# Four separate buffers for the scaled attention output, regrouped output scaling and adding on the vector engine, and a new matmul order for the final half image

A Trainium2 kernel in raw Bass, reviewed for correctness before it was run.

## The reference

~~~python
import numpy as np
import jax
import jax.numpy as jnp
def _softmax(x, axis=-1):
    return jax.nn.softmax(x, axis=axis)
def _gelu(x):
    return jax.nn.gelu(x, approximate=True)
def _silu(x):
    return jax.nn.silu(x)
def _sigmoid(x):
    return jax.nn.sigmoid(x)
def _layernorm(x, axis=-1, eps=1e-5):
    m = jnp.mean(x, axis=axis, keepdims=True)
    v = jnp.var(x, axis=axis, keepdims=True)
    return (x - m) / jnp.sqrt(v + eps)
def _scatter_add(tgt, idx, src, axis=0):
    return tgt.at[idx].add(src)
def _segment_sum(src, seg, n):
    return jax.ops.segment_sum(src, seg, n)
kernel_name = 'mk_conv_seq_d1_conv_nchw512_abba49'
def setup_inputs(seed: int = 0):
    np.random.seed(seed)
    _w = jnp.asarray
    def _rec_inputs():
        import jax
        import jax.numpy as jnp
        _gk = jax.random.key(seed)
        x = 7.22e-05 + 1 * jax.random.normal(jax.random.fold_in(_gk, 1), (16, 512, 32, 32), jnp.float32)
        return x
    x = _rec_inputs()
    def _L0_conv_setup():
        import jax, jax.numpy as jnp
        import numpy as np
        import math
        B, C, H, W = (16, 512, 32, 32)
        GROUPS = 32
        EPS = 1e-05
        def group_norm(x, w, b):
            Bx, Cx, Hx, Wx = x.shape
            xg = x.reshape(Bx, GROUPS, Cx // GROUPS, Hx, Wx)
            mean = xg.mean(axis=(2, 3, 4), keepdims=True)
            var = xg.var(axis=(2, 3, 4), keepdims=True)
            xg = (xg - mean) * jax.lax.rsqrt(var + EPS)
            xn = xg.reshape(Bx, Cx, Hx, Wx)
            return xn * w[None, :, None, None] + b[None, :, None, None]
        key = jax.random.key(seed)
        ks = jax.random.split(key, 4)
        x = jax.random.normal(ks[0], (B, C, H, W), dtype=jnp.float32)
        gn_w = jnp.ones((C,), dtype=jnp.float32)
        gn_b = jnp.zeros((C,), dtype=jnp.float32)
        qkv_w = jax.random.normal(ks[1], (3 * C, C), dtype=jnp.float32) * (1.0 / math.sqrt(C))
        qkv_b = jnp.zeros((3 * C,), dtype=jnp.float32)
        out_w = jax.random.normal(ks[2], (C, C), dtype=jnp.float32) * (1.0 / math.sqrt(C))
        out_b = jnp.zeros((C,), dtype=jnp.float32)
        return {'x': x, 'gn_w': gn_w, 'gn_b': gn_b, 'qkv_w': qkv_w, 'qkv_b': qkv_b, 'out_w': out_w, 'out_b': out_b}
    _L0_conv_all = _L0_conv_setup()
    _L0_conv_in = {k: v for k, v in _L0_conv_all.items() if k in ('gn_w', 'gn_b', 'qkv_w', 'qkv_b', 'out_w', 'out_b', )}
    del _L0_conv_all
    return {
        "x": x,
        "L0_conv_gn_w": _L0_conv_in["gn_w"],
        "L0_conv_gn_b": _L0_conv_in["gn_b"],
        "L0_conv_qkv_w": _L0_conv_in["qkv_w"],
        "L0_conv_qkv_b": _L0_conv_in["qkv_b"],
        "L0_conv_out_w": _L0_conv_in["out_w"],
        "L0_conv_out_b": _L0_conv_in["out_b"],
    }
def reference(x, L0_conv_gn_w, L0_conv_gn_b, L0_conv_qkv_w, L0_conv_qkv_b, L0_conv_out_w, L0_conv_out_b):
    import jax
    import jax.numpy as jnp
    def _L0_conv_ref(x, gn_w, gn_b, qkv_w, qkv_b, out_w, out_b):
        import jax, jax.numpy as jnp
        import numpy as np
        import math
        B, C, H, W = (16, 512, 32, 32)
        GROUPS = 32
        EPS = 1e-05
        def group_norm(x, w, b):
            Bx, Cx, Hx, Wx = x.shape
            xg = x.reshape(Bx, GROUPS, Cx // GROUPS, Hx, Wx)
            mean = xg.mean(axis=(2, 3, 4), keepdims=True)
            var = xg.var(axis=(2, 3, 4), keepdims=True)
            xg = (xg - mean) * jax.lax.rsqrt(var + EPS)
            xn = xg.reshape(Bx, Cx, Hx, Wx)
            return xn * w[None, :, None, None] + b[None, :, None, None]
        Bx, Cx, Hx, Wx = x.shape
        N = Hx * Wx
        h = group_norm(x, gn_w, gn_b)
        hf = h.reshape(Bx, Cx, N)
        qkv = jnp.einsum('oc,bcn->bon', qkv_w, hf) + qkv_b[None, :, None]
        q, k, v = jnp.split(qkv, 3, axis=1)
        q = q.transpose(0, 2, 1)
        v = v.transpose(0, 2, 1)
        scale = 1.0 / math.sqrt(Cx)
        attn = jnp.einsum('bnc,bcm->bnm', q, k) * scale
        attn = jax.nn.softmax(attn, axis=-1)
        o = jnp.einsum('bnm,bmc->bnc', attn, v)
        o = o.transpose(0, 2, 1)
        o = jnp.einsum('oc,bcn->bon', out_w, o) + out_b[None, :, None]
        return x + o.reshape(Bx, Cx, Hx, Wx)
    def _gn(v, G=32, eps=1e-5):
        B_, C_, H_, W_ = v.shape
        g = v.reshape(B_, G, C_ // G, H_, W_)
        m = jnp.mean(g, axis=(2, 3, 4), keepdims=True)
        s = jnp.var(g, axis=(2, 3, 4), keepdims=True)
        return ((g - m) / jnp.sqrt(s + eps)).reshape(v.shape)
    def _ln_c(v, eps=1e-6):
        m = jnp.mean(v, axis=1, keepdims=True)
        s = jnp.var(v, axis=1, keepdims=True)
        return (v - m) / jnp.sqrt(s + eps)
    def _ln_t(v, eps=1e-5):
        m = jnp.mean(v, axis=-1, keepdims=True)
        s = jnp.var(v, axis=-1, keepdims=True)
        return (v - m) / jnp.sqrt(s + eps)
    def _to_tokens(v):
        B_, C_, H_, W_ = v.shape
        return v.reshape(B_, C_, H_ * W_).transpose(0, 2, 1)
    def _from_tokens(t, like):
        B_, C_, H_, W_ = like.shape
        return t.transpose(0, 2, 1).reshape(B_, C_, H_, W_)
    x = _L0_conv_ref(x, L0_conv_gn_w, L0_conv_gn_b, L0_conv_qkv_w, L0_conv_qkv_b, L0_conv_out_w, L0_conv_out_b)
    return x
_drawn_inputs = setup_inputs
def setup_inputs(seed=0):
    import zlib
    import numpy as np
    out = dict(_drawn_inputs(seed))
    spreads = {'L0_conv_gn_w': (1.0, 0.6),
     'L0_conv_gn_b': (0.0, 0.1),
     'L0_conv_qkv_b': (0.0, 0.1),
     'L0_conv_out_b': (0.0, 0.1)}
    factors = {}
    for name, (base, spread) in spreads.items():
        noise = np.random.default_rng([zlib.crc32(name.encode()), seed]).standard_normal(out[name].shape)
        drawn = base * np.exp(spread * noise) if base else spread * noise
        out[name] = jnp.asarray(drawn.astype(out[name].dtype))
    for name, factor in factors.items():
        out[name] = (out[name] * factor).astype(out[name].dtype)
    return out
~~~

## The kernel before

This version passed the check below.

~~~python
from contextlib import ExitStack
import numpy as np
import concourse.bass as bass
from concourse import mybir
FP32 = mybir.dt.float32
FP32R = mybir.dt.float32r
BF16 = mybir.dt.bfloat16
ALU = mybir.AluOpType
ACT = mybir.ActivationFunctionType
AX = mybir.AxisListType
P = 128
B, C, H, W = 16, 512, 32, 32
N = H * W
GROUPS = 32
EPS = 1e-5
SCALE = 1.0 / float(C) ** 0.5
CT = C // P
MT = N // P
HALF = 512
NB = N // HALF
RING = 3
UNITS = NB * CT + MT + NB * MT
DMA = 16
T0 = 0
S0 = T0 + NB * CT
V0 = S0 + MT
S1 = V0 + MT
SCORES = (S0, S1)
BQ, BK, BV, GW, GB, BO = (CT * i for i in range(6))
def attention_kernel(nc, x, wq, wk, wv, wo_t, cols, block_avg, out):
    x_v = x.rearrange("b (k p) n -> b p k n", p=P)
    out_v = out.rearrange("b (k p) n -> b p k n", p=P)
    w_v = [[w.rearrange("(k p) n -> p k n", p=P) for w in pair] for pair in ((wk, wq), (wv, wo_t))]
    ctx = ExitStack()
    with ctx:
        def sb(name, shape, dt=FP32):
            return ctx.enter_context(nc.sbuf_tensor(name, shape, dt))
        def ps(name, shape):
            return ctx.enter_context(nc.psum_tensor(name, shape, FP32))
        def sem(name):
            return ctx.enter_context(nc.semaphore(name))
        xs = sb("xs", [P, 2, CT, N])
        h_hi, h_lo = (sb(f"h_{s}", [P, CT, N], FP32R) for s in ("hi", "lo"))
        t_hi, t_lo = (sb(f"t_{s}", [P, CT, N], FP32R) for s in ("hi", "lo"))
        v_hi, v_lo = (sb(f"v_{s}", [P, MT, C], FP32R) for s in ("hi", "lo"))
        p_hi, p_lo = (sb(f"p_{s}", [P, MT, HALF], FP32R) for s in ("hi", "lo"))
        g_hi, g_lo = (sb(f"g_{s}", [P, CT, C], FP32R) for s in ("hi", "lo"))
        u_hi, u_lo = (sb(f"u_{s}", [P, CT, C], FP32R) for s in ("hi", "lo"))
        stage = sb("stage", [P, MT + 1, HALF])
        colpart = sb("colpart", [P, HALF])
        colall = sb("colall", [P, HALF])
        inv = sb("inv", [P, HALF])
        scaled = sb("scaled", [P, 2, HALF])
        col = sb("col", [P, 6 * CT])
        avg = sb("avg", [P, P])
        ones, ones_bf = sb("ones", [P, 1]), sb("ones_bf", [P, 1], BF16)
        stats = sb("stats", [P, CT, NB, 6])
        mv = sb("mv", [P, CT, 2])
        gmean, dmean, spread, veps, rstd, h_scale, shift, h_bias, minus_half = (
            sb(n, [P, CT]) for n in ("gmean", "dmean", "spread", "veps", "rstd", "h_scale", "shift", "h_bias",
                                     "minus_half"))
        keybias = sb("keybias", [P, MT])
        t_bias, k_dir, out_bias = (sb(n, [P, CT]) for n in ("t_bias", "k_dir", "out_bias"))
        bb, bb_sum, bqk = sb("bb", [P, CT]), sb("bb_sum", [P, 1]), sb("bqk", [P, 1])
        ring = ps("ring", [P, RING, HALF])
        av = ps("av", [P, CT, HALF])
        small = ps("small", [P, HALF])
        ps_keybias = small[:, 0:MT]
        ps_mean, ps_var, ps_kd, ps_tb, ps_ob = (small[:, c:c + CT] for c in (16, 24, 32, 40, 48))
        raw = xs[:, 1, :, :].rearrange("p k n -> p (k n)").rearrange("p (k w n) -> p k w n", k=CT, w=2)
        w_hi, w_lo = (p_hi, v_hi), (p_lo, v_lo)
        product_hi, product_lo = (g_hi, u_hi), (g_lo, u_lo)
        product_bank = ([ring[:, 0, :], ring[:, 1, :], ring[:, 2, :], av[:, 0, :]],
                        [av[:, 1, :], av[:, 2, :], av[:, 3, :], av[:, 0, :]])
        product_order = (3, 0, 1, 2)
        h_full = [stage[:, 2 * q:2 * q + 2, :].rearrange("p a n -> p (a n)") for q in range(2)]
        first_full = h_full + [xs[:, 1, 0, :], xs[:, 1, 1, :]]
        h_dot = stage[:, 4:6, :].rearrange("p a n -> p (a n)")
        dot_part = [stage[:, 6 + i, :].bitcast(BF16) for i in range(3)]
        weighted = [scaled[:, 0, :], scaled[:, 1, :], inv[:, :]]
        scaled_at = [scaled[:, 0, :], scaled[:, 1, :], colpart[:, :]]
        s_col = sem("cols_loaded")
        s_w = [[sem(f"weights{w}_loaded{k}") for k in range(CT)] for w in range(2)]
        s_first = [sem(f"first_image_loaded{k}") for k in range(CT)]
        s_x = [sem(f"x_loaded{i}") for i in range(2)]
        s_stored = [sem(f"stored{i}") for i in range(2)]
        s_ones = sem("ones_set")
        s_half = sem("minus_half_set")
        s_whi = sem("weights_hi_done")
        s_wlo = [sem(f"weights{w}_lo_done") for w in range(2)]
        s_weighted = [sem(f"rows_weighted{v}") for v in range(3)]
        s_chunk = [None] + [sem(f"chunk_weighted{v}") for v in (1, 2)]
        s_prod = sem("weight_product_done")
        s_prod_hi, s_prod_lo = sem("product_hi_done"), sem("product_lo_done")
        s_bb, s_bqk = sem("bias_dot_step"), sem("bias_dot_done")
        s_vec = sem("weight_vector_done")
        s_vec_sb = sem("weight_vectors_copied")
        s_unit = sem("unit_done")
        s_kb = sem("keybias_summed")
        s_kbc = sem("keybias_copied")
        s_mean, s_var = sem("group_mean_done"), sem("group_var_done")
        s_pused = sem("p_tile_used")
        s_bank = sem("av_bank_done")
        s_thi, s_tlo = sem("t_hi_done"), sem("t_lo_done")
        s_vhi, s_vlo = sem("v_hi_done"), sem("v_lo_done")
        s_copied = sem("scores_copied")
        s_sub = sem("max_subtracted")
        s_exp = sem("exp_done")
        s_phi, s_plo = sem("p_hi_done"), sem("p_lo_done")
        s_maxh, s_maxp = sem("max_first_tiles"), sem("max_by_partition")
        s_sumh, s_sump = sem("sum_first_tiles"), sem("sum_by_partition")
        s_maxall, s_sumall = sem("max_all"), sem("sum_all")
        s_inv = sem("inverse_done")
        s_scaled, s_result = sem("output_scaled"), sem("result_done")
        s_stats, s_aggr = sem("stats_done"), sem("channel_stats_done")
        s_norm = sem("norm_step")
        s_rstd = sem("rstd_done")
        s_hf, s_hhi, s_hlo = sem("h_full_done"), sem("h_hi_done"), sem("h_lo_done")
        s_hdot = sem("h_dot_step")
        s_dpart = [sem(f"dot_part{i}_done") for i in range(3)]
        s_drest = sem("dot_rest_done")
        s_carrier = sem("wait_carrier")
        NORM = 8
        def lone_wait(eng, sem, count):
            eng.wait_ge(sem, count)
            eng.sem_inc(s_carrier, 1)
        block = ctx.enter_context(nc.Block())
        @block.sync
        def _(sp):
            def load_weights(w, k):
                for i in range(2):
                    sp.dma_start(raw[:, k, i, :], w_v[w][i][:, k, :]).then_inc(s_w[w][k], DMA)
            load_weights(0, 0)
            sp.dma_start(col[:, :], cols).then_inc(s_col, DMA)
            sp.dma_start(avg[:, :], block_avg).then_inc(s_col, DMA)
            for k in range(1, CT):
                load_weights(0, k)
            for k in range(CT):
                sp.dma_start(xs[:, 0, k, :], x_v[0, :, k, :]).then_inc(s_first[k], DMA)
            for k in range(CT):
                sp.wait_ge(s_wlo[0], k + 1)
                sp.wait_ge(s_weighted[0], k + 1)
                sp.wait_ge(s_weighted[1], k + 1)
                load_weights(1, k)
            sp.wait_ge(s_wlo[1], CT)
            sp.wait_ge(s_weighted[2], CT)
            sp.wait_ge(s_hlo, CT)
            sp.wait_ge(s_hdot, CT)
            sp.dma_start(xs[:, 1, :, :], x_v[1]).then_inc(s_x[1], DMA)
            def image(b, par, load, last=False):
                for nb in range(NB):
                    if last and nb == NB - 1:
                        for c in range(CT):
                            sp.wait_ge(s_result, b * (2 * CT) + CT * nb + c + 1)
                            sp.dma_start(out_v[b, :, c, nb * HALF:(nb + 1) * HALF],
                                         xs[:, par, c, nb * HALF:(nb + 1) * HALF]).then_inc(s_stored[par], DMA)
                        continue
                    sp.wait_ge(s_result, b * (2 * CT) + CT * (nb + 1))
                    sp.dma_start(out_v[b, :, :, nb * HALF:(nb + 1) * HALF],
                                 xs[:, par, :, nb * HALF:(nb + 1) * HALF]).then_inc(s_stored[par], DMA)
                if load:
                    sp.wait_ge(s_stored[par], (b - par) * DMA + 2 * DMA)
                    sp.dma_start(xs[:, par, :, :], x_v[b + 2]).then_inc(s_x[par], DMA)
            with sp.Fori(0, B - 3, 2) as b:
                image(b, 0, True)
                image(b + 1, 1, True)
            image(B - 2, 0, False)
            image(B - 1, 1, False, last=True)
            sp.wait_ge(s_stored[0], B // 2 * 2 * DMA)
            sp.wait_ge(s_stored[1], (B // 2 * 2 - 1 + CT) * DMA)
        @block.tensor
        def _(pe):
            def three(ps_out, st_hi, st_lo, m_hi, m_lo, first, last):
                nc.tensor.matmul(ps_out, st_hi, m_hi, start=first, stop=False)
                nc.tensor.matmul(ps_out, st_hi, m_lo, start=False, stop=False)
                return nc.tensor.matmul(ps_out, st_lo, m_hi, start=False, stop=last)
            def unit(j, stat, mov):
                for k in range(CT):
                    a = three(ring[:, j % RING, :], *stat(k), *mov(k), k == 0, k == CT - 1)
                a.then_inc(s_unit, 1)
            def weight_product(w, k, during={}):
                pe.wait_ge(s_wlo[w], k + 1)
                for i in range(CT):
                    if i in during:
                        during[i]()
                    if w and k == 0 and i == CT - 1:
                        pe.wait_ge(s_prod_lo, 1)
                    cs = slice(i * P, (i + 1) * P)
                    a = three(product_bank[w][i], w_hi[w][:, 2 * k, cs], w_lo[w][:, 2 * k, cs],
                              w_hi[w][:, 2 * k + 1, :], w_lo[w][:, 2 * k + 1, :], k == 0, k == CT - 1)
                    if k == CT - 1:
                        a.then_inc(s_prod, 1)
            def weight_vector(v, dst):
                pe.wait_ge(s_weighted[v], CT)
                for i in range(CT):
                    a = nc.tensor.matmul(dst[:, i:i + 1], weighted[v][:, i * P:(i + 1) * P], ones[:, :],
                                         start=True, stop=True)
                a.then_inc(s_vec, 1)
            def group_mean(n):
                pe.wait_ge(s_aggr, n * CT + CT)
                nc.tensor.matmul(ps_mean, avg[:, :], mv[:, :, 0], start=True, stop=True).then_inc(s_mean, 1)
            def group_var(n):
                pe.wait_ge(s_norm, n * NORM + 4)
                nc.tensor.matmul(ps_var, avg[:, :], spread[:, :], start=True, stop=True).then_inc(s_var, 1)
            for k in range(CT):
                weight_product(0, k)
            pe.wait_ge(s_ones, 2)
            weight_vector(0, ps_kd)
            weight_vector(1, ps_tb)
            def first_mean():
                pe.wait_ge(s_vec_sb, 2)
                pe.wait_ge(s_col, 2 * DMA)
                group_mean(0)
            weight_product(1, 0, {1: first_mean, 3: lambda: group_var(0)})
            weight_product(1, 1)
            weight_product(1, 2)
            pe.wait_ge(s_norm, 5)
            weight_vector(2, ps_ob)
            weight_product(1, 3)
            pe.wait_ge(s_vec_sb, 3)
            pe.wait_ge(s_prod_lo, CT)
            def output_half(b, nb, during={}):
                for m in range(MT):
                    if m in during:
                        during[m]()
                    pe.wait_ge(s_plo, b * (2 * MT) + MT * nb + m + 1)
                    for c in range(CT):
                        if nb == 1 and m == 0:
                            pe.wait_ge(s_scaled, b * (2 * CT) + c + 1)
                        cs = slice(c * P, (c + 1) * P)
                        a = three(av[:, c, :], v_hi[:, m, cs], v_lo[:, m, cs], p_hi[:, m, :], p_lo[:, m, :],
                                  m == 0, m == MT - 1)
                        if m == MT - 1:
                            a.then_inc(s_bank, 1)
                    if nb == 0 and m < MT - 1:
                        a.then_inc(s_pused, 1)
            def image(b, more):
                pe.wait_ge(s_hlo, b * CT + CT)
                for j in range(NB * CT):
                    half, i = j // CT, j % CT
                    if j >= RING:
                        pe.wait_ge(s_tlo, b * 8 + j - RING + 1)
                    unit(T0 + j,
                         lambda k: (g_hi[:, k, i * P:(i + 1) * P], g_lo[:, k, i * P:(i + 1) * P]),
                         lambda k: (h_hi[:, k, half * HALF:(half + 1) * HALF],
                                    h_lo[:, k, half * HALF:(half + 1) * HALF]))
                    if j == CT + 1:
                        for part in range(3):
                            pe.wait_ge(s_dpart[part], b + 1)
                        for m in range(MT):
                            for part in range(3):
                                a = nc.tensor.matmul(ps_keybias[:, m:m + 1], dot_part[part][:, m * P:(m + 1) * P],
                                                     ones_bf[:, :], start=part == 0, stop=part == 2)
                        a.then_inc(s_kb, 1)
                def scores(nb):
                    for m in range(MT):
                        j = SCORES[nb] + m
                        if nb == 0 and m in (0, CT):
                            pe.wait_ge(s_tlo, b * 8 + m + CT)
                        if nb == 0 and m < RING:
                            pe.wait_ge(s_tlo, b * 8 + 8 - RING + m + 1)
                        elif nb == 1 and m < RING:
                            pe.wait_ge(s_vlo, b * 8 + 8 - RING + m + 1)
                        else:
                            pe.wait_ge(s_copied, b * (2 * MT) + MT * nb + m - RING + 1)
                        unit(j,
                             lambda k: (t_hi[:, k, m * P:(m + 1) * P], t_lo[:, k, m * P:(m + 1) * P]),
                             lambda k: (h_hi[:, k, nb * HALF:(nb + 1) * HALF],
                                        h_lo[:, k, nb * HALF:(nb + 1) * HALF]))
                scores(0)
                pe.wait_ge(s_prod_lo, 2 * CT)
                for m in range(MT):
                    if m < RING:
                        pe.wait_ge(s_copied, b * (2 * MT) + MT - RING + m + 1)
                    else:
                        pe.wait_ge(s_vlo, b * 8 + m - RING + 1)
                    unit(V0 + m,
                         lambda k: (h_hi[:, k, m * P:(m + 1) * P], h_lo[:, k, m * P:(m + 1) * P]),
                         lambda k: (u_hi[:, k, :], u_lo[:, k, :]))
                scores(1)
                pe.wait_ge(s_vlo, b * 8 + 8)
                output_half(b, 0, {2: lambda: group_mean(b + 1), 4: lambda: group_var(b + 1)} if more else {})
                output_half(b, 1)
            with pe.Fori(0, B - 1) as b:
                image(b, True)
            image(B - 1, False)
        @block.scalar
        def _(act):
            def part_hi(out, ps_in, bias=0.0):
                return nc.scalar.activation(out, ps_in, ACT.Identity, bias=bias)
            def weight_part(w, k):
                act.wait_ge(s_w[w][k], 2 * DMA)
                nc.scalar.activation(w_hi[w][:, 2 * k:2 * k + 2, :], raw[:, k, :, :], ACT.Copy).then_inc(s_whi, 1)
            def product_part(w, i):
                act.wait_ge(s_prod, w * CT + i + 1)
                part_hi(product_hi[w][:, i, :], product_bank[w][i]).then_inc(s_prod_hi, 1)
            def normed(n, par, k):
                if k == 0:
                    act.wait_ge(s_norm, n * NORM + NORM)
                    act.wait_ge(s_sumh, n * 2)
                    act.wait_ge(s_plo, n * (2 * MT) - MT // 2)
                elif k >= 2:
                    act.wait_ge(s_hlo, n * CT + k - 1)
                    act.wait_ge(s_hdot, n * CT + k - 1)
                for out, done in ((h_full[k % 2], s_hf), (h_hi[:, k, :], s_hhi)):
                    nc.scalar.activation(out, xs[:, par, k, :], ACT.Identity, bias=h_bias[:, k:k + 1],
                                         scale=h_scale[:, k:k + 1]).then_inc(done, 1)
            for k in range(CT):
                weight_part(0, k)
            weight_part(1, 0)
            product_part(0, product_order[0])
            weight_part(1, 1)
            for i in product_order[1:]:
                product_part(0, i)
            weight_part(1, 2)
            weight_part(1, 3)
            act.wait_ge(s_norm, NORM)
            for k in range(CT):
                if k >= 2:
                    act.wait_ge(s_wlo[1], k - 1)
                    act.wait_ge(s_weighted[2], k - 1)
                nc.scalar.activation(first_full[k], xs[:, 0, k, :], ACT.Identity, bias=h_bias[:, k:k + 1],
                                     scale=h_scale[:, k:k + 1]).then_inc(s_hf, 1)
            act.wait_ge(s_hf, CT)
            act.wait_ge(s_hhi, CT - 1)
            nc.scalar.activation(h_hi[:, CT - 1, :], first_full[CT - 1], ACT.Copy).then_inc(s_hhi, 1)
            for i in product_order:
                product_part(1, i)
            act.wait_ge(s_vec_sb, 2)
            act.wait_ge(s_bqk, 1)
            def copy_scores(b, nb):
                for m in range(MT):
                    act.wait_ge(s_unit, b * UNITS + SCORES[nb] + m + 1)
                    if nb == 1 and m in (0, MT // 2):
                        act.wait_ge(s_plo, b * (2 * MT) + m + MT // 2)
                        act.wait_ge(s_sumh if m == 0 else s_sump, b * 2 + 1)
                    nc.scalar.activation(stage[:, m, :], ring[:, (SCORES[nb] + m) % RING, :], ACT.Identity,
                                         bias=keybias[:, m:m + 1]).then_inc(s_copied, 1)
            def exponential(b, nb, m):
                act.wait_ge(s_sub, b * (2 * MT) + MT * nb + m + 1)
                nc.scalar.activation(stage[:, m, :], stage[:, m, :], ACT.Exp, scale=SCALE).then_inc(s_exp, 1)
            def p_part(b, nb, m):
                act.wait_ge(s_exp, b * (2 * MT) + MT * nb + m + 1)
                if nb == 1:
                    if m < MT - 1:
                        act.wait_ge(s_pused, b * (MT - 1) + m + 1)
                    else:
                        act.wait_ge(s_bank, b * (2 * CT) + CT)
                nc.scalar.activation(p_hi[:, m, :], stage[:, m, :], ACT.Copy).then_inc(s_phi, 1)
            def v_part(b, m):
                act.wait_ge(s_unit, b * UNITS + V0 + m + 1)
                part_hi(v_hi[:, m, :], ring[:, (V0 + m) % RING, :]).then_inc(s_vhi, 1)
            def image(b, par, more):
                for j in range(NB * CT):
                    half, i = j // CT, j % CT
                    act.wait_ge(s_unit, b * UNITS + T0 + j + 1)
                    part_hi(t_hi[:, i, half * HALF:(half + 1) * HALF], ring[:, (T0 + j) % RING, :],
                            t_bias[:, i:i + 1]).then_inc(s_thi, 1)
                    if j == 0:
                        act.wait_ge(s_hdot, b * CT + CT)
                        nc.scalar.activation(dot_part[0], h_dot, ACT.Copy).then_inc(s_dpart[0], 1)
                    if j == 2:
                        act.wait_ge(s_drest, b + 1)
                        nc.scalar.activation(dot_part[1], h_dot, ACT.Copy).then_inc(s_dpart[1], 1)
                act.wait_ge(s_kb, b + 1)
                nc.scalar.activation(keybias[:, :], ps_keybias, ACT.Identity, bias=bqk[:, :]).then_inc(s_kbc, 1)
                act.wait_ge(s_kbc, b + 1)
                copy_scores(b, 0)
                for m in range(2):
                    v_part(b, m)
                for m in range(MT):
                    exponential(b, 0, m)
                    if m + 2 < MT:
                        v_part(b, m + 2)
                    p_part(b, 0, m)
                copy_scores(b, 1)
                exponential(b, 1, 0)
                for m in range(MT):
                    if m + 1 < MT:
                        exponential(b, 1, m + 1)
                    p_part(b, 1, m)
                if more:
                    for k in range(CT):
                        normed(b + 1, 1 - par, k)
            with act.Fori(0, B - 3, 2) as b:
                image(b, 0, True)
                image(b + 1, 1, True)
            image(B - 2, 0, True)
            image(B - 1, 1, False)
        @block.gpsimd
        def _(pool):
            nc.gpsimd.memset(minus_half[:, :], -0.5).then_inc(s_half, 1)
            pool.wait_ge(s_half, 1)
            pool.wait_ge(s_bb, 2)
            nc.gpsimd.partition_all_reduce(bqk[:, :], bb_sum[:, :], P, bass.bass_isa.ReduceOp.add).then_inc(s_bqk, 1)
            def inverse_deviation(n):
                pool.wait_ge(s_norm, n * NORM + 5)
                nc.gpsimd.tensor_tensor(rstd[:, :], veps[:, :], minus_half[:, :], ALU.pow).then_inc(s_rstd, 1)
            def h_part(n, k, full):
                pool.wait_ge(s_hf, n * CT + k + 1)
                pool.wait_ge(s_hhi, n * CT + k + 1)
                nc.gpsimd.tensor_tensor(h_lo[:, k, :], full, h_hi[:, k, :].bitcast(FP32),
                                        ALU.subtract).then_inc(s_hlo, 1)
            def over_partitions(b, nb, op, ready, done):
                lone_wait(pool, ready, b * 2 + nb + 1)
                nc.gpsimd.partition_all_reduce(colall[:, :], colpart[:, :], P, op).then_inc(done, 1)
            def weighted_rows(v, w, side, bias, k):
                pool.wait_ge(s_w[w][k], 2 * DMA)
                rows, by = raw[:, k, side, :], col[:, bias + k:bias + k + 1].to_broadcast([P, C])
                if k == 0:
                    nc.gpsimd.tensor_tensor(weighted[v], rows, by, ALU.mult).then_inc(s_weighted[v], 1)
                else:
                    chunk = stage[:, MT, :]
                    pool.wait_ge(s_weighted[v], k)
                    nc.gpsimd.tensor_tensor(chunk, rows, by, ALU.mult).then_inc(s_chunk[v], 1)
                    pool.wait_ge(s_chunk[v], k)
                    nc.gpsimd.tensor_tensor(weighted[v], weighted[v], chunk, ALU.add).then_inc(s_weighted[v], 1)
            pool.wait_ge(s_col, 2 * DMA)
            for k in range(CT):
                weighted_rows(1, 0, 1, BK, k)
            pool.wait_ge(s_weighted[1], CT)
            for k in range(CT - 1):
                weighted_rows(2, 1, 1, BV, k)
            inverse_deviation(0)
            weighted_rows(2, 1, 1, BV, CT - 1)
            for k in (0, 2):
                h_part(0, k, first_full[k])
            def image(b, more):
                over_partitions(b, 0, bass.bass_isa.ReduceOp.max, s_maxp, s_maxall)
                over_partitions(b, 0, bass.bass_isa.ReduceOp.add, s_sump, s_sumall)
                over_partitions(b, 1, bass.bass_isa.ReduceOp.max, s_maxp, s_maxall)
                if more:
                    inverse_deviation(b + 1)
                    for k in range(CT):
                        h_part(b + 1, k, h_full[k % 2])
                over_partitions(b, 1, bass.bass_isa.ReduceOp.add, s_sump, s_sumall)
            with pool.Fori(0, B - 1) as b:
                image(b, True)
            image(B - 1, False)
        @block.vector
        def _(dve):
            nc.vector.memset(ones[:, :], 1.0).then_inc(s_ones, 1)
            nc.vector.memset(ones_bf[:, :], 1.0).then_inc(s_ones, 1)
            dve.wait_ge(s_col, 2 * DMA)
            nc.vector.tensor_tensor(bb[:, :], col[:, BQ:BQ + CT], col[:, BK:BK + CT], ALU.mult).then_inc(s_bb, 1)
            dve.wait_ge(s_bb, 1)
            nc.vector.tensor_reduce(bb_sum[:, :], bb[:, :], AX.X, ALU.add).then_inc(s_bb, 1)
            def weight_rest(w, k):
                dve.wait_ge(s_whi, w * CT + k + 1)
                nc.vector.tensor_tensor(w_lo[w][:, 2 * k:2 * k + 2, :], raw[:, k, :, :],
                                        w_hi[w][:, 2 * k:2 * k + 2, :].bitcast(FP32), ALU.subtract).then_inc(s_wlo[w], 1)
            def weighted_rows(k):
                dve.wait_ge(s_w[0][k], 2 * DMA)
                rows, by = raw[:, k, 0, :], col[:, BQ + k:BQ + k + 1]
                if k == 0:
                    a = nc.vector.tensor_scalar(weighted[0], rows, by, None, ALU.mult)
                else:
                    dve.wait_ge(s_weighted[0], k)
                    a = nc.vector.scalar_tensor_tensor(weighted[0], rows, by, weighted[0], ALU.mult, ALU.add)
                a.then_inc(s_weighted[0], 1)
            def product_rest(w, i):
                dve.wait_ge(s_prod_hi, w * CT + product_order.index(i) + 1)
                nc.vector.tensor_tensor(product_lo[w][:, i, :], product_bank[w][i],
                                        product_hi[w][:, i, :].bitcast(FP32), ALU.subtract).then_inc(s_prod_lo, 1)
            def channel_stats(n, par, loaded=None):
                if loaded is not None:
                    dve.wait_ge(s_x[par], loaded)
                for k in range(CT):
                    if loaded is None:
                        dve.wait_ge(s_first[k], DMA)
                    for s in range(NB):
                        nc.vector.bn_stats(stats[:, k, s, :],
                                           xs[:, par, k, s * HALF:(s + 1) * HALF]).then_inc(s_stats, 1)
                lone_wait(dve, s_stats, (n + 1) * (CT * NB))
                for k in range(CT):
                    nc.vector.bn_aggr(mv[:, k, :], stats[:, k, :, :].rearrange("p s e -> p (s e)")).then_inc(s_aggr, 1)
            def about_mean(n):
                at = n * NORM
                dve.wait_ge(s_mean, n + 1)
                nc.vector.tensor_copy(gmean[:, :], ps_mean).then_inc(s_norm, 1)
                nc.vector.tensor_tensor(dmean[:, :], ps_mean, mv[:, :, 0], ALU.subtract).then_inc(s_norm, 1)
                dve.wait_ge(s_norm, at + 2)
                nc.vector.tensor_tensor(shift[:, :], dmean[:, :], dmean[:, :], ALU.mult).then_inc(s_norm, 1)
                dve.wait_ge(s_norm, at + 3)
                nc.vector.tensor_tensor(spread[:, :], shift[:, :], mv[:, :, 1], ALU.add).then_inc(s_norm, 1)
            def variance(n):
                dve.wait_ge(s_var, n + 1)
                nc.vector.tensor_scalar(veps[:, :], ps_var, EPS, None, ALU.add).then_inc(s_norm, 1)
            def affine(n, step):
                if step == 0:
                    dve.wait_ge(s_rstd, n + 1)
                    a = nc.vector.tensor_tensor(h_scale[:, :], rstd[:, :], col[:, GW:GW + CT], ALU.mult)
                else:
                    dve.wait_ge(s_norm, n * NORM + 5 + step)
                    if step == 1:
                        a = nc.vector.tensor_tensor(shift[:, :], h_scale[:, :], gmean[:, :], ALU.mult)
                    else:
                        a = nc.vector.tensor_tensor(h_bias[:, :], col[:, GB:GB + CT], shift[:, :], ALU.subtract)
                a.then_inc(s_norm, 1)
            def dot_step(n, k, full):
                dve.wait_ge(s_hf, n * CT + k + 1)
                if k == 0:
                    nc.vector.tensor_scalar(h_dot, full, k_dir[:, 0:1], None, ALU.mult).then_inc(s_hdot, 1)
                else:
                    dve.wait_ge(s_hdot, n * CT + k)
                    nc.vector.scalar_tensor_tensor(h_dot, full, k_dir[:, k:k + 1], h_dot, ALU.mult,
                                                   ALU.add).then_inc(s_hdot, 1)
            def dot_rest(n):
                dve.wait_ge(s_dpart[0], n + 1)
                nc.vector.tensor_tensor(h_dot, h_dot, dot_part[0], ALU.subtract).then_inc(s_drest, 1)
            def dot_last(n):
                dve.wait_ge(s_dpart[1], n + 1)
                nc.vector.tensor_tensor(dot_part[2], h_dot, dot_part[1], ALU.subtract).then_inc(s_dpart[2], 1)
            for k in range(CT):
                weight_rest(0, k)
                weighted_rows(k)
            channel_stats(0, 0)
            weight_rest(1, 0)
            dve.wait_ge(s_vec, 2)
            nc.vector.tensor_copy(k_dir[:, :], ps_kd).then_inc(s_vec_sb, 1)
            nc.vector.tensor_copy(t_bias[:, :], ps_tb).then_inc(s_vec_sb, 1)
            product_rest(0, product_order[0])
            dve.wait_ge(s_vec_sb, 2)
            about_mean(0)
            weight_rest(1, 1)
            variance(0)
            weight_rest(1, 2)
            for step in range(3):
                affine(0, step)
            def first_hi(k):
                dve.wait_ge(s_hf, k + 1)
                nc.vector.tensor_copy(h_hi[:, k, :], first_full[k]).then_inc(s_hhi, 1)
            def first_lo(k):
                dve.wait_ge(s_hhi, k + 1)
                nc.vector.tensor_tensor(h_lo[:, k, :], first_full[k], h_hi[:, k, :].bitcast(FP32),
                                        ALU.subtract).then_inc(s_hlo, 1)
            product_rest(0, product_order[1])
            first_hi(0)
            product_rest(0, product_order[2])
            first_hi(1)
            weight_rest(1, 3)
            first_hi(2)
            first_lo(1)
            product_rest(0, product_order[3])
            first_lo(3)
            dve.wait_ge(s_vec, 3)
            nc.vector.tensor_tensor(out_bias[:, :], ps_ob, col[:, BO:BO + CT], ALU.add).then_inc(s_vec_sb, 1)
            dve.wait_ge(s_vec_sb, 3)
            for k in range(CT):
                dot_step(0, k, first_full[k])
            for i in product_order:
                product_rest(1, i)
            def over_tiles(b, nb, first, op, ready, half_done, done):
                if first:
                    dve.wait_ge(ready, b * (2 * MT) + MT * nb + MT // 2)
                    nc.vector.tensor_reduce(stage[:, MT, :], stage[:, 0:MT // 2, :].rearrange("p s n -> p n s"),
                                            AX.X, op).then_inc(half_done, 1)
                else:
                    dve.wait_ge(ready, b * (2 * MT) + MT * (nb + 1))
                    dve.wait_ge(half_done, b * 2 + nb + 1)
                    nc.vector.tensor_reduce(colpart[:, :], stage[:, MT // 2:MT + 1, :].rearrange("p s n -> p n s"),
                                            AX.X, op).then_inc(done, 1)
            def key_max(b, nb, first):
                over_tiles(b, nb, first, ALU.max, s_copied, s_maxh, s_maxp)
            def key_sum(b, nb, first):
                over_tiles(b, nb, first, ALU.add, s_exp, s_sumh, s_sump)
            def subtract_max(b, nb, m):
                if m == 0:
                    dve.wait_ge(s_maxall, b * 2 + nb + 1)
                nc.vector.tensor_tensor(stage[:, m, :], stage[:, m, :], colall[:, :], ALU.subtract).then_inc(s_sub, 1)
            def p_rest(b, nb, m):
                dve.wait_ge(s_phi, b * (2 * MT) + MT * nb + m + 1)
                nc.vector.tensor_tensor(p_lo[:, m, :], stage[:, m, :], p_hi[:, m, :].bitcast(FP32),
                                        ALU.subtract).then_inc(s_plo, 1)
            def v_rest(b, m):
                dve.wait_ge(s_vhi, b * 8 + m + 1)
                nc.vector.tensor_tensor(v_lo[:, m, :], ring[:, (V0 + m) % RING, :], v_hi[:, m, :].bitcast(FP32),
                                        ALU.subtract).then_inc(s_vlo, 1)
            def inverse(b, nb):
                dve.wait_ge(s_sumall, b * 2 + nb + 1)
                nc.vector.reciprocal(inv[:, :], colall[:, :]).then_inc(s_inv, 1)
            def scale_output(b, nb, c):
                dve.wait_ge(s_inv, b * 2 + nb + 1)
                dve.wait_ge(s_bank, b * (2 * CT) + CT * nb + c + 1)
                if c == 3:
                    dve.wait_ge(s_result, b * (2 * CT) + CT * nb + 1)
                nc.vector.tensor_tensor(scaled_at[c % 3], av[:, c, :], inv[:, :], ALU.mult).then_inc(s_scaled, 1)
            def add_input(b, par, nb, c):
                dve.wait_ge(s_scaled, b * (2 * CT) + CT * nb + c + 1)
                here = xs[:, par, c, nb * HALF:(nb + 1) * HALF]
                nc.vector.scalar_tensor_tensor(here, scaled_at[c % 3], out_bias[:, c:c + 1], here, ALU.add,
                                               ALU.add).then_inc(s_result, 1)
            def image(b, par, more):
                for j in range(NB * CT):
                    half, i = j // CT, j % CT
                    here = slice(half * HALF, (half + 1) * HALF)
                    dve.wait_ge(s_thi, b * 8 + j + 1)
                    nc.vector.scalar_tensor_tensor(t_lo[:, i, here], ring[:, (T0 + j) % RING, :], t_bias[:, i:i + 1],
                                                   t_hi[:, i, here].bitcast(FP32), ALU.add,
                                                   ALU.subtract).then_inc(s_tlo, 1)
                    if j == 1:
                        dot_rest(b)
                    if j == 3:
                        dot_last(b)
                key_max(b, 0, True)
                key_max(b, 0, False)
                for m in range(2):
                    v_rest(b, m)
                for m in range(MT):
                    subtract_max(b, 0, m)
                    if m >= 1:
                        p_rest(b, 0, m - 1)
                    if m + 2 < MT:
                        v_rest(b, m + 2)
                    if m == MT // 2:
                        key_sum(b, 0, True)
                p_rest(b, 0, MT - 1)
                key_sum(b, 0, False)
                dve.wait_ge(s_sump, b * 2 + 1)
                key_max(b, 1, True)
                inverse(b, 0)
                if more:
                    channel_stats(b + 1, 1 - par, (b - par) * (DMA // 2) + DMA)
                key_max(b, 1, False)
                if more:
                    about_mean(b + 1)
                subtract_max(b, 1, 0)
                subtract_max(b, 1, 1)
                for m in range(2, MT):
                    subtract_max(b, 1, m)
                    if more and m >= MT - 2:
                        affine(b + 1, 2 * (m - MT + 2))
                    if m < MT - 1:
                        p_rest(b, 1, m - 2)
                    if more and m == MT - 2:
                        affine(b + 1, 1)
                    if more and m == 4:
                        variance(b + 1)
                key_sum(b, 1, True)
                for c in range(3):
                    scale_output(b, 0, c)
                add_input(b, par, 0, 0)
                scale_output(b, 0, 3)
                add_input(b, par, 0, 1)
                add_input(b, par, 0, 2)
                p_rest(b, 1, MT - 3)
                dve.wait_ge(s_result, b * (2 * CT) + 3)
                key_sum(b, 1, False)
                if more:
                    dve.wait_ge(s_sump, b * 2 + 2)
                    dve.wait_ge(s_plo, b * (2 * MT) + 2 * MT - 2)
                    dot_step(b + 1, 0, h_full[0])
                    dot_step(b + 1, 1, h_full[1])
                p_rest(b, 1, MT - 2)
                p_rest(b, 1, MT - 1)
                add_input(b, par, 0, 3)
                if more:
                    dot_step(b + 1, 2, h_full[0])
                    dot_step(b + 1, 3, h_full[1])
                inverse(b, 1)
                if more:
                    for c in range(3):
                        scale_output(b, 1, c)
                    add_input(b, par, 1, 0)
                    scale_output(b, 1, 3)
                    for c in range(1, CT):
                        add_input(b, par, 1, c)
                else:
                    for c in range(CT):
                        scale_output(b, 1, c)
                        add_input(b, par, 1, c)
            with dve.Fori(0, B - 3, 2) as b:
                image(b, 0, True)
                image(b + 1, 1, True)
            image(B - 2, 0, True)
            image(B - 1, 1, False)
def kernel(x, L0_conv_gn_w, L0_conv_gn_b, L0_conv_qkv_w, L0_conv_qkv_b, L0_conv_out_w, L0_conv_out_b):
    import concourse.bacc as bacc
    from concourse.bass_utils import run_bass_kernel_spmd
    rows = np.concatenate([np.asarray(a).reshape(-1, P) for a in
                           (L0_conv_qkv_b, L0_conv_gn_w, L0_conv_gn_b, L0_conv_out_b)])
    arrays = {
        "x_in": np.ascontiguousarray(x).reshape(B, C, N),
        "wq": np.ascontiguousarray(L0_conv_qkv_w[0:C]),
        "wk": np.ascontiguousarray(L0_conv_qkv_w[C:2 * C]),
        "wv": np.ascontiguousarray(L0_conv_qkv_w[2 * C:3 * C]),
        "wo_t": np.ascontiguousarray(np.asarray(L0_conv_out_w).T),
        "cols": np.ascontiguousarray(rows.T),
        "block_avg": np.kron(np.eye(P * GROUPS // C), np.full((C // GROUPS,) * 2, GROUPS / C)).astype(np.float32),
    }
    nc = bacc.Bacc("TRN2", target_bir_lowering=False, num_devices=1, dynamic_dma_scratch_size=1024)
    ins = [nc.dram_tensor(n, a.shape, mybir.dt.from_np(a.dtype), kind="ExternalInput").ap() for n, a in arrays.items()]
    out = nc.dram_tensor("out", (B, C, N), FP32, kind="ExternalOutput").ap()
    attention_kernel(nc, *ins, out)
    r = run_bass_kernel_spmd(nc, [arrays], core_ids=[0])
    return r.results[0]["out"].reshape(B, C, H, W)
~~~

## The change

The scaled output tiles used to rotate through three buffers, so the fourth channel block had to wait until the first had been added to the input. The change uses `colall` as a fourth buffer while it holds no live maximum or sum, so all four scalings can run together and then all four additions. For the last half of the last image, the tensor engine runs key tiles 5 to 7 bank by bank. The first output bank then finishes earlier, and its scaling and store overlap the remaining matmuls.

~~~diff
--- before.py
+++ after.py
@@ -77,9 +77,9 @@
         first_full = h_full + [xs[:, 1, 0, :], xs[:, 1, 1, :]]
         h_dot = stage[:, 4:6, :].rearrange("p a n -> p (a n)")
         dot_part = [stage[:, 6 + i, :].bitcast(BF16) for i in range(3)]
         weighted = [scaled[:, 0, :], scaled[:, 1, :], inv[:, :]]
-        scaled_at = [scaled[:, 0, :], scaled[:, 1, :], colpart[:, :]]
+        scaled_at = [scaled[:, 0, :], scaled[:, 1, :], colpart[:, :], colall[:, :]]
         s_col = sem("cols_loaded")
         s_w = [[sem(f"weights{w}_loaded{k}") for k in range(CT)] for w in range(2)]
         s_first = [sem(f"first_image_loaded{k}") for k in range(CT)]
         s_x = [sem(f"x_loaded{i}") for i in range(2)]
@@ -218,22 +218,25 @@
             weight_vector(2, ps_ob)
             weight_product(1, 3)
             pe.wait_ge(s_vec_sb, 3)
             pe.wait_ge(s_prod_lo, CT)
-            def output_half(b, nb, during={}):
-                for m in range(MT):
-                    if m in during:
-                        during[m]()
-                    pe.wait_ge(s_plo, b * (2 * MT) + MT * nb + m + 1)
-                    for c in range(CT):
-                        if nb == 1 and m == 0:
-                            pe.wait_ge(s_scaled, b * (2 * CT) + c + 1)
-                        cs = slice(c * P, (c + 1) * P)
-                        a = three(av[:, c, :], v_hi[:, m, cs], v_lo[:, m, cs], p_hi[:, m, :], p_lo[:, m, :],
-                                  m == 0, m == MT - 1)
-                        if m == MT - 1:
-                            a.then_inc(s_bank, 1)
-                    if nb == 0 and m < MT - 1:
+            def output_half(b, nb, during={}, last=False):
+                ending = 3 if last else 0
+                steps = [(m, c) for m in range(MT - ending) for c in range(CT)]
+                steps += [(m, c) for c in range(CT) for m in range(MT - ending, MT)]
+                for m, c in steps:
+                    if c == 0:
+                        if m in during:
+                            during[m]()
+                        pe.wait_ge(s_plo, b * (2 * MT) + MT * nb + m + 1)
+                    if nb == 1 and m == 0:
+                        pe.wait_ge(s_scaled, b * (2 * CT) + c + 1)
+                    cs = slice(c * P, (c + 1) * P)
+                    a = three(av[:, c, :], v_hi[:, m, cs], v_lo[:, m, cs], p_hi[:, m, :], p_lo[:, m, :],
+                              m == 0, m == MT - 1)
+                    if m == MT - 1:
+                        a.then_inc(s_bank, 1)
+                    elif nb == 0 and c == CT - 1:
                         a.then_inc(s_pused, 1)
             def image(b, more):
                 pe.wait_ge(s_hlo, b * CT + CT)
                 for j in range(NB * CT):
@@ -279,9 +282,9 @@
                          lambda k: (u_hi[:, k, :], u_lo[:, k, :]))
                 scores(1)
                 pe.wait_ge(s_vlo, b * 8 + 8)
                 output_half(b, 0, {2: lambda: group_mean(b + 1), 4: lambda: group_var(b + 1)} if more else {})
-                output_half(b, 1)
+                output_half(b, 1, last=not more)
             with pe.Fori(0, B - 1) as b:
                 image(b, True)
             image(B - 1, False)
         @block.scalar
@@ -581,15 +584,15 @@
                 nc.vector.reciprocal(inv[:, :], colall[:, :]).then_inc(s_inv, 1)
             def scale_output(b, nb, c):
                 dve.wait_ge(s_inv, b * 2 + nb + 1)
                 dve.wait_ge(s_bank, b * (2 * CT) + CT * nb + c + 1)
-                if c == 3:
-                    dve.wait_ge(s_result, b * (2 * CT) + CT * nb + 1)
-                nc.vector.tensor_tensor(scaled_at[c % 3], av[:, c, :], inv[:, :], ALU.mult).then_inc(s_scaled, 1)
+                if nb == 0 and c == 3:
+                    dve.wait_ge(s_sub, b * (2 * MT) + 2 * MT)
+                nc.vector.tensor_tensor(scaled_at[c], av[:, c, :], inv[:, :], ALU.mult).then_inc(s_scaled, 1)
             def add_input(b, par, nb, c):
                 dve.wait_ge(s_scaled, b * (2 * CT) + CT * nb + c + 1)
                 here = xs[:, par, c, nb * HALF:(nb + 1) * HALF]
-                nc.vector.scalar_tensor_tensor(here, scaled_at[c % 3], out_bias[:, c:c + 1], here, ALU.add,
+                nc.vector.scalar_tensor_tensor(here, scaled_at[c], out_bias[:, c:c + 1], here, ALU.add,
                                                ALU.add).then_inc(s_result, 1)
             def image(b, par, more):
                 for j in range(NB * CT):
                     half, i = j // CT, j % CT
@@ -636,35 +639,30 @@
                         affine(b + 1, 1)
                     if more and m == 4:
                         variance(b + 1)
                 key_sum(b, 1, True)
-                for c in range(3):
+                for c in range(CT):
                     scale_output(b, 0, c)
-                add_input(b, par, 0, 0)
-                scale_output(b, 0, 3)
-                add_input(b, par, 0, 1)
-                add_input(b, par, 0, 2)
+                for c in range(CT):
+                    add_input(b, par, 0, c)
                 p_rest(b, 1, MT - 3)
-                dve.wait_ge(s_result, b * (2 * CT) + 3)
+                dve.wait_ge(s_result, b * (2 * CT) + CT)
                 key_sum(b, 1, False)
                 if more:
                     dve.wait_ge(s_sump, b * 2 + 2)
                     dve.wait_ge(s_plo, b * (2 * MT) + 2 * MT - 2)
                     dot_step(b + 1, 0, h_full[0])
                     dot_step(b + 1, 1, h_full[1])
                 p_rest(b, 1, MT - 2)
                 p_rest(b, 1, MT - 1)
-                add_input(b, par, 0, 3)
                 if more:
                     dot_step(b + 1, 2, h_full[0])
                     dot_step(b + 1, 3, h_full[1])
                 inverse(b, 1)
                 if more:
-                    for c in range(3):
+                    for c in range(CT):
                         scale_output(b, 1, c)
-                    add_input(b, par, 1, 0)
-                    scale_output(b, 1, 3)
-                    for c in range(1, CT):
+                    for c in range(CT):
                         add_input(b, par, 1, c)
                 else:
                     for c in range(CT):
                         scale_output(b, 1, c)
~~~

## The check

The check is the build for the chip, then a run in the instruction-level simulator with its race detector on. The run must end, and the outputs must be finite and agree with the reference within bounds. The ways it can end:

A. it passes
B. a data race: two accesses to the same memory (SBUF, PSUM or DRAM) that nothing orders, a PSUM bank conflict among them
C. a semaphore race: a wait that different increments can meet, or an increment or clear that is not ordered with a wait and can change what the wait sees
D. deadlock or hang: instructions wait on each other for ever, whether the build finds the cycle, the simulator stops, or the run times out
E. NaN or inf turns up in an output or on the way
F. wrong values: finite, but they differ from the reference by more than the check allows
G. a read of memory that was never written or still holds another tile's data, or an access out of bounds
H. the build refuses the kernel: no space, an operand or instruction that the hardware rules do not allow, or a check of the builder such as low-precision accumulation
I. the chip stops the program with an error

## The review, before the run

**`colall` as `scaled_at[3]` (least trusted place).** The Pool engine writes this buffer four times per image. `subtract_max` and `inverse` read it, and now `scale_output(.., 3)` writes it and `add_input(.., 3)` reads it.

First half:
- Pool's max for nb=1 lands before `subtract_max(b,1,0)`, which waits for `s_maxall` at 2b+2. This orders Pool's write before the new DVE write.
- The last readers are the eight subtractions of nb=1. The new `dve.wait_ge(s_sub, b * (2 * MT) + 2 * MT)` asks for 16b+16, the count after the sixteenth subtraction of image b. All sixteen are issued earlier on DVE, so it cannot block.
- `add_input(b,0,3)` waits for `s_scaled` at 8b+4.
- Pool's next write is the nb=1 sum. It waits for `s_sump` at 2b+2, which `key_sum(b,1,False)` raises. That instruction follows `dve.wait_ge(s_result, b * (2 * CT) + CT)`, so all four additions are finished.

Second half:
- `scale_output(b,1,3)` has no `s_sub` wait and needs none. Its `s_inv` wait at 2b+2 shows that `inverse(b,1)` has finished reading `colall`. That inverse itself waited for `s_sumall` at 2b+2, so Pool's write is ordered too.
- The read in `add_input(b,1,3)` precedes Pool's next max. Pool waits for `s_maxp` at 2b+3, raised by a later DVE instruction that also waits for a still later `s_maxh`. This relies on DVE completing in order. The passing version relied on the same thing: `inverse(b,0)` reads `colall`, and only the later `key_max(b,1,False)` releases Pool.

**`colpart` as `scaled_at[2]`.** The write in nb=0 follows `s_maxall`, so Pool has read the maxima. `key_sum(b,1,False)` overwrites it only after `s_result` reaches 8b+4. The write in nb=1 follows `s_sumall`, through `inverse`. Safe.

**`scaled` and `inv`.** Half 1 rewrites `scaled` after that same `s_result` wait. `inverse(b,1)` rewrites `inv` after the additions have waited for every `s_scaled` of half 0. With four distinct buffers, the removed `s_result` wait for c == 3 has nothing left to protect.

**PE step list.**
- With `last` false, `ending` is 0. The first list holds all 32 pairs in the old order and the second is empty.
- `s_bank` rises four times per half. `s_pused` rises at c = 3 for m = 0..6 of nb=0, seven per image as before, which matches `b * (MT - 1) + m + 1`.
- In the last half, m = 0..4 run over all banks, then m = 5, 6, 7 run for c = 0, 1, 2, 3. The `s_plo` waits for 5, 6 and 7 occur at c = 0, before any other bank uses those tiles.
- Each bank still sees m = 0..7 in order, with start at 0 and stop at 7. Each of the four accumulation groups owns its own 2 KiB bank, so interleaving them clears nothing. The sums are unchanged.
- `s_bank` still rises in c order, so DVE reads bank c while PE writes only later banks.

**Deadlock.** DVE waits for nb=0 `s_bank` before `p_rest(b,1,5)`. PE's nb=0 half needs only earlier `s_plo` counts and the group statistics, which DVE has already issued. DVE issues `p_rest` 5, 6 and 7 of nb=1 before its first wait on an nb=1 bank. Pool's `h_part` and `dot_step` chain keeps its order.

**Stores.** `s_result` still reaches 8b+4 after half 0 and 8b+8 after half 1, in c order. The counts on the sync queue hold, including the per-block stores of the last image.

**Other checks.** `colall` is FP32 [128, 512], the shape the output needs. Each scaling still has one PSUM input. The c = 3 scaling still carries three waits. No memory is added.

Chances: A 93%, B 3%, C 1%, D 1%, E 0.3%, F 0.7%, G 0.3%, H 0.4%, I 0.3%.

Forecast: A

## The result

The version passed the check.

## An earlier try

An earlier version of this change failed with a data race:

~~~text
RaceCondition: Single-core race (core 0)
WRITE(colall) without proper synchronization with prior op READ(colall) which is DVE instruction #129, but this WRITE is only synchronized with DVE instructions through #128.
Prior Instruction I-3096 : DVE TensorTensor out=[dt.float32@stage_set+3584:[[4608, 128], [1, 512]]] in=[dt.float32@stage_set+3584:[[4608, 128], [1, 512]], dt.float32@colall_set:[[512, 128], [1, 512]]] op=AluOpType.subtract  update:S[max_subtracted]++1
Current Instruction I-3114 : DVE TensorTensor wait:S[av_bank_done]>=R[DVE_tmp_2919] out=[dt.float32@colall_set:[[512, 128], [1, 512]]] in=[dt.float32@av_set+1536:[[2048, 128], [1, 512]], dt.float32@inv_set:[[512, 128], [1, 512]]] op=AluOpType.mult  update:S[output_scaled]++1
~~~

From that version to this one:

~~~diff
--- before.py
+++ after.py
@@ -585,6 +585,8 @@
             def scale_output(b, nb, c):
                 dve.wait_ge(s_inv, b * 2 + nb + 1)
                 dve.wait_ge(s_bank, b * (2 * CT) + CT * nb + c + 1)
+                if nb == 0 and c == 3:
+                    dve.wait_ge(s_sub, b * (2 * MT) + 2 * MT)
                 nc.vector.tensor_tensor(scaled_at[c], av[:, c, :], inv[:, :], ALU.mult).then_inc(s_scaled, 1)
             def add_input(b, par, nb, c):
                 dve.wait_ge(s_scaled, b * (2 * CT) + CT * nb + c + 1)
~~~

## Which parts matter

Each of these was run through the same check:

- the change without its part at lines 283 to 587 (from `output_half(b, 1)`) of the kernel before: deadlocked ("DeadlockException: Deadlock detected! / simulate(): machine quiescent with 47 timeline(s) still parked — deadlock: /   core 0 I-2048: parked on SemWait { wait: SyncWait { sync_type: semaphore, id: 166, ant_name: Some("h_dot_step"), wait_mode: sem_ge_reg, wait_value: None, wait_reg: Some("Activation_tmp_2044") }, receive_overhead_ns: 8 }")
- the change without its part at lines 640 to 647 (from `for c in range(3):`) of the kernel before: deadlocked ("DeadlockException: Deadlock detected! / simulate(): machine quiescent with 49 timeline(s) still parked — deadlock: /   core 0 I-2254: parked on SemWait { wait: SyncWait { sync_type: semaphore, id: 146, ant_name: Some("max_subtracted"), wait_mode: sem_ge_reg, wait_value: None, wait_reg: Some("Activation_tmp_2251") }, receive_overhead_ns: 8 }")

## Why

**`colall` as fourth buffer, first half.** Each image's last reader of the maxima is `subtract_max(b, 1, 7)`. The next writer is `scale_output(b, 0, 3)`, on the same engine. Between them stands `dve.wait_ge(s_sub, b * (2 * MT) + 2 * MT)`. `s_sub` rises sixteen times an image, so 16b+16 is met only when the last subtraction is done. All sixteen subtractions are earlier in DVE order, so the wait cannot block itself.

The earlier try lacked only this wait and failed there. Its message pairs a subtraction at `stage_set+3584` with a write that reads `av_set+1536`. As 3584 is 7 × 512 and 1536 is 3 × 512, these are m = 7 and c = 3. The write was covered "through #128" and the read was #129. This fits the code of an image with `more`: `affine(b + 1, 1)` comes just before the last subtraction, and step 2 waits for it. The message does not name #128, so this is a reading.

**`colall`, second half.** No `s_sub` wait is needed. `dve.wait_ge(s_inv, b * 2 + nb + 1)` shows that `inverse(b, 1)` has finished reading, and that inverse had waited for Pool's sum through `s_sumall`.

**`colall` against Pool.** Pool's second sum waits for `s_sump` from `key_sum(b, 1, False)`, which follows all four first-half additions. Its next maximum waits for `s_maxp` from a DVE instruction later than `add_input(b, par, 1, 3)`.

**The old `s_result` wait had to go together with the regrouping.** The run without lines 283 to 587 restores `if c == 3: dve.wait_ge(s_result, ...)` but keeps the new call order. In image 0 DVE then meets the wait for `s_result` ≥ 1 before its fourth scaling. The first increment comes from `add_input(b, par, 0, 0)`, later on the same queue, so DVE waits for itself.

ACT, parked on `h_dot_step`, is a consequence. `normed(1, 1, 2)` needs `s_hdot` ≥ 5, and `dot_step(1, 0, ...)` lies behind the stuck wait. That version would also scale c = 3 into `scaled_at[0]` while the addition reads `colall` (not run to that point).

**Four additions per half.** The run without lines 640 to 647 restores the old group, while the later `add_input(b, par, 0, 3)` stays deleted. `s_result` then rises 3 + 4 = 7 in image 0. The second store of image 0 waits for 8, and the load of image 2 follows that store.

In image 1, DVE reaches `channel_stats(2, 0, 16)`, which waits for that load, before its own `add_input(1, 1, 0, 0)`, which would be the eighth increment. DVE waits for SP, and SP waits for a later DVE instruction. ACT stops at `exponential(1, 1, 0)` on `max_subtracted`, because those subtractions come after `channel_stats`.

**PE order.** With `last` false the step list is the old one. With it true, each bank still sees m = 0 to 7 in order, with start at 0 and stop at 7. The four open groups lie in four banks. The Trainium skill's page "PSUM — Partial Sum Buffer" says a first matmul clears bits only in its own bank. `s_bank` still rises in c order, and PE does not return to a finished bank. `s_plo` for m = 5, 6, 7 is awaited at c = 0, and DVE issues those `p_rest` calls before any second-half bank wait.

**Not settled.** No run isolates the PE order; its support is the pass and the code. Whether `s_result` ≥ 8b+4 is tighter than needed is not run: `colpart` alone needs 8b+3. No timing is shown.

## On a chip

The passing run was in the simulator, and nothing shown ran this kernel on a chip. Handing `colall` to Pool for a maximum rests on a later DVE instruction's semaphore meaning that earlier DVE accesses are finished. The Trainium skill's page "VectorE: DVE Perf Modes" reports measured same-engine read-after-write hazards without a semaphore but gives no measurement of this write-after-read case, so that assumption stays open.

## The review in hindsight

The review forecast A and was right. The deciding step was its treatment of `colall` in the first half. It named the last readers as "the eight subtractions of nb=1" and matched them to "16b+16, the count after the sixteenth subtraction of image b". The earlier try shows that this wait alone separated a race from the pass.

It then asked separately why the second half needs no such wait, and closed that with `s_inv`. Its note that the handover to Pool "relies on DVE completing in order" agrees with the detector's wording, "synchronized with DVE instructions through #128".

Its count of `s_result`, 8b+4 and then 8b+8, is the one the second left-out run breaks, at seven in image 0.

There is one small flaw and one omission. "The c = 3 scaling still carries three waits" holds only for the first half; in the second half it now carries two. It also said the removed `s_result` wait "has nothing left to protect" without saying that keeping it in the new order would hang DVE on itself, as the first left-out run did.

## What to carry to other kernels

When a buffer gains a second use, list its last reader or writer on each engine in the old use and find, for each, a wait or an explicit drain that covers it, even when, off the tensor engine, it shares an engine with the new writer; here cover that ended one instruction short was reported as a race. When instructions on one queue are regrouped, check every wait against the place of its increment, because a wait that ends up ahead of an increment it needs on the same queue hangs that queue. When a call is moved, recount its semaphore per trip: one missing increment stalled a later image through the load and store queue.
